# A change to a kernel

A Trainium2 kernel in raw Bass. Each change is traced through the code before it is run; then its result is given, and at the end why.

## The inputs

From the reference program:

~~~python
kernel_name = 'mk_decoder_preln_d1_seqx_r8_77fd4f'
~~~

The reference program's inputs, by name, type and shape:

~~~text
x: float32 [8, 128, 128]
ctx_1024: float32 [8, 128, 128]
mask_Bx1xSxS2_bk1: bool [8, 1, 128, 128]
L0_attn_Wq_w: float32 [128, 128]
L0_attn_Wq_b: float32 [128]
L0_attn_Wk_w: float32 [128, 128]
L0_attn_Wk_b: float32 [128]
L0_attn_Wv_w: float32 [128, 128]
L0_attn_Wv_b: float32 [128]
L0_attn_convq_w: float32 [128, 128, 3]
L0_attn_convq_b: float32 [128]
L0_attn_convk_w: float32 [128, 128, 3]
L0_attn_convk_b: float32 [128]
L0_attn_qproj_w: float32 [128, 256]
L0_attn_qproj_b: float32 [128]
L0_attn_kproj_w: float32 [128, 256]
L0_attn_kproj_b: float32 [128]
L0_attn_tau1_w: float32 [256, 1, 3]
L0_attn_tau1_b: float32 [256]
L0_attn_tau2_w: float32 [16, 256, 1]
L0_attn_tau2_b: float32 [16]
L0_attn_del1_w: float32 [256, 1, 3]
L0_attn_del1_b: float32 [256]
L0_attn_del2_w: float32 [16, 256, 1]
L0_attn_del2_b: float32 [16]
L0_attn_out_w: float32 [128, 128]
L0_attn_out_b: float32 [128]
L0_xattn_Wq: float32 [128, 128]
L0_xattn_bq: float32 [128]
L0_xattn_Wk: float32 [128, 128]
L0_xattn_bk: float32 [128]
L0_xattn_Wv: float32 [128, 128]
L0_xattn_bv: float32 [128]
L0_xattn_Wo: float32 [128, 128]
L0_xattn_bo: float32 [128]
L0_ffn_router_w: float32 [64, 128]
L0_ffn_e_bias: float32 [64]
L0_ffn_Wg: float32 [64, 128, 64]
L0_ffn_Wu: float32 [64, 128, 64]
L0_ffn_Wd: float32 [64, 64, 128]
L0_ffn_SWg: float32 [128, 128]
L0_ffn_SWu: float32 [128, 128]
L0_ffn_SWd: float32 [128, 128]
~~~

## The kernel

This version passes the check below. Parts that the changes do not touch are left out, as marked.

~~~python
from contextlib import ExitStack
import concourse.bass as bass
from concourse import mybir
F32 = mybir.dt.float32
F32R = mybir.dt.float32r
F16 = mybir.dt.float16
BF16 = mybir.dt.bfloat16
I32 = mybir.dt.int32
U8 = mybir.dt.uint8
ALU = mybir.AluOpType
ACT = mybir.ActivationFunctionType
AX = mybir.AxisListType
P = 128
B = 8
T = B * P
H, DK = 16, 8
G = 4
J = H // G
HALF = T // 2
E, I = 64, 64
PAIRS = E * I // P
GE = 8
TOP_GROUPS, TOP_K = 4, 8
ROUTE_SCALE = 2.5
EPS = 1e-5
STEPS = 2 * B
S_MAX = 2 * G
Q_PARTS, K_PARTS = (0, 1, 0), (0, 0, 1)
PER_HALF = PAIRS + 1
UNITS = 2 * PER_HALF
LAG = 3
RING = 5
ROWS = 4
FIRST = 4
PIECES = 6
EARLY_PAIRS = 17
PAIR_LOADS = {8: (5, 6, 7, 8, 9), 11: (10,), 12: (11, 12), 13: (13, 14, 15), 14: (16, 17), 15: (18, 19, 20)}
SCALE = DK ** -0.5
MASKED = -1e15 / SCALE
TAKEN = -3e38
RSQRT_MAGIC = 1597463007.0
PACK_A = dict(ident=P, cq=3 * P, qp1T=P, qp2T=P, cqb=1, qpb=1, ck=3 * P, kp1T=P, kp2T=P, ckb=1, kpb=1,
              wqT=P, wkT=P, tau1=6, tau1b=2, del1=6, del1b=2, tau2T=32, del2T=32, bq=1, bk=1, tau2b=1,
              wvT=P, bv=P, bo=P, del2b=H, woT=P)
FOLD_LAST = "kpb"
PACK_B = dict(wq=P, wk=P, wv=P, wo=P, bq=1, bk=1, bv=P, bo=P, routerT=E, e_bias=E)
def columns(pack):
    at, out = 0, {}
    for name, n in pack.items():
        out[name] = (at, at + n)
        at += n
    return out, at
def decoder_layer(nc, x, ctxT, mask, pack_a, pack_b, w3, rowsd, outT):
    cols_a, n_a = columns(PACK_A)
    cols_b, n_b = columns(PACK_B)
    with ExitStack() as ctx:
        def sb(name, shape, dt=F32):
            return ctx.enter_context(nc.sbuf_tensor(name, shape, dt))
        def sem(name):
            return ctx.enter_context(nc.semaphore(name))
        bank = [ctx.enter_context(nc.psum_tensor(f"bank{i}", [P, 512], F32)) for i in range(8)]
        split_rows = nc.dram_tensor("split_rows", (3, P, 3, T), F32, kind="Internal").ap()
        kept = cols_a["ident"][1]
        SPREAD = 2 * FIRST - 2
        pa = sb("pa", [P, n_a])
        pb = sb("pb", [P, n_b])
        A = lambda name: pa[:, cols_a[name][0]:cols_a[name][1]]
        Bw = lambda name: pb[:, cols_b[name][0]:cols_b[name][1]]
        ident = A("ident")
        ring = sb("ring", [P, RING, 3, P])
        xres = sb("xres", [P, B, P])
        xnT = sb("xnT", [P, B, P + 2])
        qin = sb("qin", [P, B, P + 2])
        kin = sb("kin", [P, B, P + 2])
        ctxs = sb("ctxs", [P, B, P])
        xn = sb("xn", [P, B, P])
        maskb = sb("maskb", [P, B, P], BF16)
        identb = sb("identb", [P, P], BF16)
# ... lines 79 to 104 left out
        qst = by_group("qst")
        kst = [by_group("kst0"), by_group("kst1")]
        kbd = stack_at["kbd"].rearrange("p (s g j t) -> p s g j t", s=2, g=G, j=J)
# ... lines 108 to 113 left out
        rawmax = sb("rawmax", [P, 2, G, J])
# ... lines 115 to 118 left out
        rec = sb("rec", [P, H])
# ... lines 120 to 123 left out
        HB, HE = B // 2, B // 2 * E
# ... lines 125 to 133 left out
        def split_weights(pair):
            flat = stacks[:, PIECES * P * pair:PIECES * P * (pair + 1)]
            return flat.rearrange("p (i m c) -> p i m c", i=2, m=3)
# ... lines 137 to 232 left out
        def chain(eng, step):
            count = [0]
            def link(ins):
                ins.then_inc(step, 1)
                count[0] += 1
                eng.wait_ge(step, count[0])
            return link, count
        def normalise(eng, link, n, lo, hi, fused):
# ... lines 241 to 255 left out
            for b in range(lo, hi):
                eng.tensor_scalar(xn[:, b, :], xres[:, b, :], mv[:, b, 0:1], nwt[:, 1, b:b + 1],
                                  ALU.subtract, ALU.mult).then_inc(xn_ready, 1)
        def normalise_one(eng, link, n, b):
            y, a, vh = (nwt[:, i, b:b + 1] for i in range(1, 4))
            v = nwt[:, 0, b:b + 1]
            eng.wait_ge(stats_ready, B * n + b + 1)
            link(eng.tensor_scalar(v, mv[:, b, 1:2], EPS, None, ALU.add))
            eng.tensor_scalar(vh, mv[:, b, 1:2], EPS, -0.5, ALU.add, ALU.mult)
            link(eng.tensor_scalar(y.bitcast(I32), v.bitcast(I32), -0.5, RSQRT_MAGIC, ALU.mult, ALU.add))
            for _ in range(3):
                link(eng.tensor_scalar(a, vh, y, y, ALU.mult, ALU.mult))
                link(eng.tensor_scalar(y, a, 1.5, y, ALU.add, ALU.mult))
            eng.tensor_scalar(xn[:, b, :], xres[:, b, :], mv[:, b, 0:1], nwt[:, 1, b:b + 1],
                              ALU.subtract, ALU.mult).then_inc(xn_ready, 1)
        def add_bias(eng, bias, lo, hi, done):
            eng.wait_ge(xn_ready, done)
            eng.tensor_tensor(xres[:, lo:hi, :], xres[:, lo:hi, :],
                              bias.unsqueeze(1).broadcast_to([P, hi - lo, P]), ALU.add).then_inc(bias_added, 1)
        def gelu_half(r, b):
            return conv[:, 2 + r, b:b + 4, :] if b < 4 else xn[:, 4 * r:4 * r + 4, :]
        def gelu_of(r, b):
            return gelu_half(r, 4 * (b // 4))[:, b % 4, :]
        def wait(eng, signal, value):
            if not isinstance(value, int) or value > 0:
                eng.wait_ge(signal, value)
        split_unit = {FIRST + i + i // 2: EARLY_PAIRS + i for i in range(PER_HALF - EARLY_PAIRS)}
        load_unit = {n + 7: pair + RING for n, pair in split_unit.items() if pair + RING < PER_HALF}
        def loaded(pair):
            return 16 * (pair // RING + 1)
        def spread_in(n):
            before = n // ROWS - 1 - (1 if n > PER_HALF and n % ROWS == PER_HALF % ROWS else 0)
            return 32 * before + 32
        @block.sync
        def _(sp):
# ... lines 291 to 298 left out
            def load(pair):
                if pair >= RING:
                    sp.wait_ge(wlo_ready, pair + 1 - RING)
                sp.dma_start(ring[:, pair % RING, :, :], w3v[:, pair, :, :]).then_inc(ld_w[pair % RING], 16)
            for pair in range(RING):
                load(pair)
            def put_rows(i, hl, first, parts):
                for m, a in enumerate(parts):
                    sp.dma_start(split_rows[i, :, m, P * first:T],
                                 hl[:, a, first:B, :].bitcast(F32).rearrange("p b t -> p (b t)")).then_inc(rows_put[i], 16)
            def get_rows(i, st, lo, hi, quarters):
                src = split_rows[i].rearrange("(g j d) m t -> j (d m) g t", g=G, j=J)
                for j in quarters:
                    sp.dma_start(st[32 * j + S_MAX:32 * j + 32, :, lo:hi, :].bitcast(F32).rearrange("p g b t -> p g (b t)"),
                                 src[j, :, :, P * lo:P * hi]).then_inc(rows_got[i][lo // 2], 16)
            def get_maxima(lo):
                for j in range(J):
                    sp.dma_start(kst[1][32 * j:32 * j + S_MAX, :, lo:lo + 4, :].bitcast(F32).rearrange("p g b t -> p g (b t)"),
                                 kst[0][32 * j:32 * j + S_MAX, :, 4:B, :].bitcast(F32).rearrange("p g b t -> p g (b t)"))\
                        .then_inc(maxima_got, 16)
# ... lines 319 to 349 left out
            for s in range(1, STEPS):
# ... lines 351 to 353 left out
                elif s < B:
                    sp.wait_ge(rows_got[0][2 if s < 6 else 3], 64)
                else:
                    sp.wait_ge(rows_got[2][b // 4 * 2], 64)
                    sp.wait_ge(maxima_got, 128)
                wait(sp, scored, G * (s - 1))
                for j in range(J):
                    sp.dma_start(kbd[32 * j:32 * j + 32, s % 2, :, j, :].bitcast(F32),
# ... lines 362 to 365 left out
            def coefficient_rows(n):
                c = n // PER_HALF
                sp.wait_ge(gate_scaled, n + 1 - ROWS)
                e0 = 2 * (n - PER_HALF * c) - 2
                for r in range(2):
                    sp.dma_start(spread[I * r:I * r + I, n % ROWS, :, :].rearrange("p b t -> p (b t)"),
                                 rowsd[c, e0 + r:e0 + r + 1, :].broadcast_to([I, HALF])).then_inc(ld_c[n % ROWS], 16)
            def rows_out(c):
                sp.wait_ge(rowsT_copied, c + 1)
                sp.dma_start(rowsd[c, :, :], coef_rows[:, c, :]).then_inc(rows_stored, 16)
                sp.wait_ge(rows_stored, 16 * (c + 1))
# ... lines 377 to 390 left out
        def _(pe):
            def half(t, c, shift=1):
                return t[:, 4 * c:4 * c + 4, shift:shift + P]
            def mm(out, lhsT, rhs, start=True, stop=True):
                return pe.matmul(out, lhsT, rhs, start=start, stop=stop)
            def turn_inputs(n, c, out):
                for b in range(4 * c, 4 * c + 4):
                    pe.wait_ge(xn_ready, B * n + b + 1)
                    last = pe.transpose(out[:, P * (b % 4):P * (b % 4) + P], xn[:, b, :], ident)
                last.then_inc(xT_done, 1)
            def stack(out, m, hl, c, g, signal):
                mm(out[:, :], pick[:, m, g, :], hl[:, 0, 4 * c:4 * c + 4, :], True, False)
                mm(out[:, :], pick[:, m + 1, g, :], hl[:, 1, 4 * c:4 * c + 4, :], False, True).then_inc(signal, 1)
            pe.wait_ge(ld_f, 16)
            for n, (conv_w, proj, bias) in enumerate((("cq", "qp2T", "cqb"), ("ck", "kp2T", "ckb"))):
                for k in range(3):
                    c0 = cols_a[conv_w][0] + P * k
                    mm(bank[2 + n][:, P * k:P * k + P], pa[:, c0:c0 + P], A(proj))
                mm(bank[4][:, n:n + 1], A(proj), A(bias)).then_inc(folded, 1)
            for c in range(2):
                turn_inputs(0, c, bank[c])
# ... lines 412 to 415 left out
            for c in range(2):
                pe.wait_ge(xT_copied, c + 1)
                mm(bank[5 + c][:, :], A("wqT"), half(xnT, c)).then_inc(in_done, 1)
            for c in range(2):
                mm(bank[7 - 7 * c][:, :], A("wkT"), half(xnT, c)).then_inc(in_done, 1)
            pe.wait_ge(fold_copied, 4)
            pe.wait_ge(in_copied, 2)
# ... lines 423 to 437 left out
            for c in range(2):
                mm(bank[1 + c][:, :], Bw("wk"), ctxs[:, 4 * c:4 * c + 4, :]).then_inc(k2_done, 1)
            def values(n, c, out):
                for b in range(4 * c, 4 * c + 4):
                    last = mm(out[:, P * (b % 4):P * (b % 4) + P], xnT[:, b, 1:1 + P] if n == 0 else ctxs[:, b, :],
                              A("wvT") if n == 0 else Bw("wv"))
                last.then_inc(v_done, 1)
# ... lines 445 to 449 left out
            def first_queries(g):
                wait(pe, qst_ready, g - 1)
                stack(bank[5 + g % 2], 0, qhl, 0, g, q_stacked)
            def first_keys(g):
                wait(pe, kst_ready, g - 1)
                stack(bank[7 - 7 * (g % 2)], 2, khl[0], 0, g, k_stacked)
# ... lines 456 to 458 left out
            first_keys(2)
            first_queries(1)
            first_keys(3)
            first_queries(2)
            first_queries(3)
            d0 = cols_a["del2T"][0]
            def delta(lo, hi):
                pe.wait_ge(gelu_done, 6)
                for b in range(lo, hi):
                    for r in range(2):
                        last = mm(bank[7][:, H * b:H * b + H], gelu_of(r, b), pa[:, d0 + H * r:d0 + H * r + H],
                                  r == 0, r == 1)
                last.then_inc(delta_done, hi - lo)
            def second_values(c):
                if c == 0:
                    pe.wait_ge(delta_sum, 2)
                else:
                    pe.wait_ge(v_copied, 3)
                values(1, c, bank[7])
            def scores(s, g):
                n, b = s // B, s % B
                i = G * s + g
                if g == 0 and s == 0:
                    pe.wait_ge(kbd_first_high, 1)
                    pe.wait_ge(kbd_first, 1)
                elif g == 0:
                    pe.wait_ge(kbd_ready[s % 2], 16 * J * ((s + 1) // 2))
                    if s in (4, 6):
                        pe.wait_ge(rows_got[1][s // 2], 64)
                if n == 1 and b % 4 == 0:
                    pe.wait_ge(qst_odd if g % 2 else qst_ready, (0 if g % 2 else G) + 2 * (b // 4) + g // 2 + 1)
                wait(pe, maxed, i - 1)
                out = bank[i % 2]
                if n == 1:
                    pe.matmul(out[:, :].rearrange("p (g k) -> p g k", g=J), identb[:, :],
                              maskb[:, b, :].unsqueeze(1).broadcast_to([P, J, P]), start=True, stop=False)
                mm(out[:, :], qst[:, g, b, :], kbd[:, s % 2, g, :, :], n == 0, True).then_inc(scored, 1)
            def turn_max(s):
                wait(pe, qbd_high, s)
                wait(pe, qbd_ready, s)
                wait(pe, qst_odd, {8: 2, 12: 4}.get(s, 0))
                pe.matmul(bank[5][:, :], identr[:, :], qst[:, :, s % B, :], start=True, stop=False,
                          skip_group_check=True)
                pe.wait_ge(max_split, s + 1)
                pe.matmul(bank[5][:, :].rearrange("p (g t) -> p g t", g=G), negmax[:, :],
                          identr[:, :].unsqueeze(1).broadcast_to([P, G, P]), start=False, stop=True,
                          skip_group_check=True).then_inc(max_turned, 1)
            def scoresT(s, g):
                n, b = s // B, s % B
                i = G * s + g
                if g == 0:
                    pe.wait_ge(qbd_high, s + 1)
                    pe.wait_ge(qbd_ready, s + 1)
                wait(pe, exped, i - 1)
                out = bank[2 + i % 2]
                if n == 1:
                    pe.matmul(out[:, :].rearrange("p (g q) -> p g q", g=J), maskb[:, b, :],
                              identb[:, :].unsqueeze(1).broadcast_to([P, J, P]), start=True, stop=False)
                mm(out[:, :], kst[n][:, g, b, :], qbd[:, s % 2, g, :, :], n == 0, True).then_inc(scoredT, 1)
            def pv(s, g):
                i = G * s + g
                pe.wait_ge(exped, i + 1)
                if g == 0:
                    wait(pe, o_copied, s)
                for j in range(J):
                    last = mm(bank[4][32 * j:32 * j + DK + 1, P * g:P * g + P], vs[s // B][:, s % B, J * g + j, :],
                              probs[:, i % 8, j, :])
                last.then_inc(pv_done, 1)
            def turn_out(s):
                pe.wait_ge(o_copied, s + 1)
                wait(pe, residual, s)
                for g in range(G):
                    last = pe.transpose(bank[6][:, P * g:P * g + P], oT[:, g, :], ident)
                last.then_inc(o_turned, 1)
            def turn_on(s):
                pe.wait_ge(normed, s + 1)
                pe.transpose(bank[6][:, 0:P], on[:, :, :].rearrange("p h d -> p (h d)"), ident)\
                    .then_inc(on_turned, 1)
            def project(s):
                pe.wait_ge(on_copied, s + 1)
                mm(bank[6][:, P:2 * P], onT[:, :], A("woT") if s < B else Bw("wo")).then_inc(projected, 1)
            def second_inputs(c):
                pe.wait_ge(v_copied, 4)
                pe.wait_ge(qst_ready, G + 2 * c)
                turn_inputs(1, c, bank[7])
            def second_queries(c):
                pe.wait_ge(xT_copied, 3 + c)
                mm(bank[7][:, :], Bw("wq"), half(xnT, c)).then_inc(q_done, 1)
            def second_stack(c, g):
                pe.wait_ge(qlo_ready, 3 + c)
                if g == 2:
                    pe.wait_ge(qst_ready, G + 2 * c + 1)
                if g == 3:
                    pe.wait_ge(qst_odd, 2 * c + 1)
                stack(bank[7 - 2 * (g % 2)], 0, qhl, c, g, q_stacked)
            r0, r1 = cols_b["routerT"]
            def router_scores(c, out):
                pe.wait_ge(x3T_ready, c + 1)
                for b in range(4 * c, 4 * c + 4):
                    last = mm(out[:, E * (b % 4):E * (b % 4) + E], xnT[:, b, 1:1 + P], pb[:, r0:r1])
                last.then_inc(logits_done, 1)
# ... lines 560 to 649 left out
            def accumulate_residual(b):
                pe.wait_ge(residual, B + b + 1)
                pe.matmul(bank[b // 4][:, P * (b % 4):P * (b % 4) + P], xres[:, b, :], ident,
                          start=(b % 4 == 0), stop=False, skip_group_check=True)
            def products(n, of=(0, 1)):
                c, p, pair = n // PER_HALF, n % 2, n % PER_HALF
                xh, xl = xhl[:, 0, HALF * c:HALF * c + HALF], xhl[:, 1, HALF * c:HALF * c + HALF]
                pe.wait_ge(wlo_ready, pair + 1)
                for m in of:
                    freed = gate_scaled if n - 2 < FIRST else h_done
                    out, signal, used = ((bank[2 + p], gate_done, gate_scaled), (bank[4 + p], up_done, freed))[m]
                    wait(pe, used, n + (-1))
                    mm(out[:, :], whi(pair)[:, m, :], xh, True, False)
                    mm(out[:, :], whi(pair)[:, m, :], xl, False, False)
                    mm(out[:, :], wlo(pair)[:, m, :], xh, False, True).then_inc(signal, 1)
            def turn_coefficients(c):
                pe.wait_ge(coef_ready, c + 1)
                for b in range(4):
                    last = pe.transpose(bank[6 - 5 * c][0:E, P * b:P * b + P], coef[:, b, :], ident)
                last.then_inc(rowsT_done, 1)
# ... lines 670 to 676 left out
            project(STEPS - 1)
            pe.wait_ge(maxed, G * STEPS)
            for b in range(4):
                accumulate_residual(b)
            def unit(n):
# ... lines 682 to 709 left out
                if n >= LAG:
# ... lines 711 to 719 left out
                    pe.matmul(acc, wlo(pair)[:, 2, :], hhi[:, w, :], start=False, stop=stop,
                              skip_group_check=True).then_inc(down_done, 1)
                if n == 5:
                    turn_inputs(2, 1, bank[1])
# ... lines 724 to 729 left out
        def _(act):
            def half(t, c, shift=0):
                return t[:, 4 * c:4 * c + 4, shift:shift + P]
            def four(b):
                return bank[b][:, :].rearrange("p (b t) -> p b t", b=4)
            def copy_inputs(n, c, b):
                act.wait_ge(xT_done, 2 * n + c + 1)
                act.activation(half(xnT, c, 1), four(b), ACT.Copy).then_inc(xT_copied, 1)
# ... lines 738 to 746 left out
            def first_tap(n, r, w, bias):
                w0, b0 = cols_a[w][0] + 3 * r, cols_a[bias][0] + r
                act.activation(conv[:, 2 * n + r, :, :], xnT[:, :, 0:P], ACT.Identity,
                               bias=pa[:, b0:b0 + 1], scale=pa[:, w0:w0 + 1]).then_inc(conv_part, 1)
            def biased(dst, n, bias, banks):
                for c in range(2):
                    act.wait_ge(in_done, 2 * n + c + 1)
                    act.activation(half(dst, c, 1), four(banks[c]), ACT.Identity, bias=A(bias)).then_inc(in_copied, 1)
            def high_keys(n, c, b, bias):
                act.activation(half(khl[n][:, 0, :, :], c), four(b), ACT.Identity, bias=bias).then_inc(khi_ready, 1)
            def stacked_keys(n, c, g, b=7):
                act.wait_ge(k_stacked, G * (2 * n + c) + g + 1)
                act.activation(half(kst[n][:, g, :, :], c), four(b), ACT.Identity,
                               bias=key_rows[:, g:g + 1]).then_inc(kst_ready, 1)
            act.wait_ge(ld_a, 16)
            t0 = cols_a["tau2T"][0]
            act.activation(tau2r[:, :, :, :].rearrange("p r h d -> p (r h) d"),
                           pa[:, t0:t0 + 2 * H].unsqueeze(2).broadcast_to([P, 2 * H, DK]), ACT.Copy).then_inc(const_ready, 1)
            act.wait_ge(xT_copied, 2)
            first_tap(0, 0, "tau1", "tau1b")
# ... lines 767 to 781 left out
            def high_queries(c):
                act.wait_ge(q_ready, c + 1)
                act.activation(half(qhl[:, 0, :, :], c), half(qc, c), ACT.Copy).then_inc(qhi_ready, 1)
# ... lines 785 to 796 left out
                stacked_keys(0, 0, g, 7 - 7 * (g % 2))
            act.wait_ge(rows_ready, 3)
            act.wait_ge(kst_ready, G)
            for j in range(2):
                r = slice(32 * j, 32 * j + 32)
                last = act.activation(kbd[r, 0, :, j, :], kst[0][r, :, 0, :].bitcast(F32), ACT.Copy)
            last.then_inc(kbd_first_high, 1)
            act.activation(warm[:, :], xnT[:, 0, 0:1], ACT.Exp).then_inc(exp_loaded, 1)
            def delta_weights(c):
                d = edelta[:, 4 * c:4 * c + 4, :]
                act.wait_ge(delta_sum, c + 1)
                act.wait_ge(halves_ready, 1)
                act.activation(d, d, ACT.Tanh, scale=0.5).then_inc(delta_ready, 1)
                act.wait_ge(delta_ready, 2 * c + 1)
                act.activation(d, d, ACT.Exp, scale=0.5, bias=halves[:, :]).then_inc(delta_ready, 1)
            def copy_o(s):
                act.wait_ge(pv_done, G * s + G)
                wait(act, o_turned, s)
                act.activation(oT[:, :, :].rearrange("p g t -> p (g t)"), bank[4][:, :], ACT.Copy)\
                    .then_inc(o_copied, 1)
            def copy_on(s):
                act.wait_ge(on_turned, s + 1)
                wait(act, projected, s)
                act.activation(onT[:, :], bank[6][:, 0:P], ACT.Copy).then_inc(on_copied, 1)
            def exponential(s, g):
                i = G * s + g
                act.wait_ge(scoredT, i + 1)
                wait(act, pv_done, i - 7)
                act.activation(probs[:, i % 8, :, :].rearrange("p j t -> p (j t)"), bank[2 + i % 2][:, :],
                               ACT.Exp, scale=SCALE).then_inc(exped, 1)
            def queries_with_max(s):
                act.wait_ge(max_turned, s + 1)
                wait(act, scoredT, G * (s - 1))
                for j in range(J - 1 if s < B else 2):
                    r = slice(32 * j, 32 * j + 32)
                    last = act.activation(qbd[r, s % 2, :, j, :], bank[5][r, :].rearrange("p (g t) -> p g t", g=G),
                                          ACT.Copy)
                last.then_inc(qbd_high, 1)
            def expert_inputs(c, b):
                act.wait_ge(xT_done, 4 + c + 1)
                act.activation(half(xnT, c, 1), four(b), ACT.Copy).then_inc(x3T_ready, 1)
                act.activation(xhl[:, 0, HALF * c:HALF * c + HALF].rearrange("p (b t) -> p b t", b=4),
                               four(b), ACT.Copy).then_inc(xhi_ready, 1)
            def router_scores(c):
                act.wait_ge(logits_done, c + 1)
                act.activation(bank[7][:, 0:HE], bank[1][:, 0:HE], ACT.Sigmoid).then_inc(scores_ready, 1)
            def high_weights(pair):
                act.wait_ge(ld_w[pair % RING], loaded(pair))
                act.activation(whi(pair), ring[:, pair % RING, :, :], ACT.Copy).then_inc(whi_ready, 1)
            def second_stacked(c, g):
                act.wait_ge(q_stacked, G * (1 + c) + g + 1)
                act.activation(half(qst[:, g, :, :], c), four(7), ACT.Copy).then_inc(qst_ready, 1)
            for s in range(STEPS + 1):
                inputs, making = {6: 0, 10: 1}.get(s), {7: 0, 11: 1}.get(s)
                if making is not None:
                    act.wait_ge(q_done, 3 + making)
                    act.activation(half(qhl[:, 0, :, :], making), four(7), ACT.Identity, bias=Bw("bq"))\
                        .then_inc(qhi_ready, 1)
                if s < STEPS:
                    queries_with_max(s)
                if s == STEPS - 1:
                    act.wait_ge(logits_done, 1)
                    act.activation(sc[:, 0:HB, :], bank[7][:, 0:HE].rearrange("p (b e) -> p b e", b=HB), ACT.Exp,
                                   scale=-1.0).then_inc(scores_ready, 1)
                if s >= 1:
                    copy_o(s - 1)
                if s in (0, 2):
# ... lines 864 to 901 left out
            def copy_rows(c, b):
                act.wait_ge(rowsT_done, c + 1)
                act.activation(coef_rows[:, c, :], bank[b][0:E, :], ACT.Copy).then_inc(rowsT_copied, 1)
            def high_product(n):
                act.wait_ge(h_done, n + 1)
                wait(act, down_done, n - 3)
                act.activation(hhi[:, n % 4, :].rearrange("p (b t) -> p b t", b=4), hx[n % 4],
                               ACT.Copy).then_inc(hhi_ready, 1)
# ... lines 910 to 915 left out
        def _(dve):
            link, steps = chain(dve, dve_step)
            def stats_of(b):
                link(dve.bn_stats(stats[:, b, :], xres[:, b, :]))
                dve.bn_aggr(mv[:, b, :], stats[:, b, :]).then_inc(stats_ready, 1)
            def half(t, c, shift=0):
                return t[:, 4 * c:4 * c + 4, shift:shift + P]
            def four(b):
                return bank[b][:, :].rearrange("p (b t) -> p b t", b=4)
# ... lines 925 to 942 left out
            def later_taps(n, w):
                for r in range(2):
                    w0 = cols_a[w][0] + 3 * r
                    dve.wait_ge(conv_part, 2 * n + r + 1)
                    y = conv[:, 2 * n + r, :, :]
                    link(dve.scalar_tensor_tensor(out=y, in0=xnT[:, :, 1:1 + P], scalar=pa[:, w0 + 1:w0 + 2],
                                                  in1=y, op0=ALU.mult, op1=ALU.add))
                    dve.scalar_tensor_tensor(out=y, in0=xnT[:, :, 2:2 + P], scalar=pa[:, w0 + 2:w0 + 3],
                                             in1=y, op0=ALU.mult, op1=ALU.add).then_inc(conv_done, 1)
            dve.wait_ge(ld_a, 16)
            dve.wait_ge(xT_copied, 2)
# ... lines 954 to 961 left out
            last.then_inc(picks_ready, 1)
            dve.tensor_copy(identb[:, :], ident).then_inc(dve_step, 1)
            dve.tensor_copy(identr[:, :], ident).then_inc(dve_step, 1)
            steps[0] += 2
            def values(n, c, bias, b0):
                dve.wait_ge(v_done, 2 * n + (c + 1 if n else 2 - c))
                for b in range(4 * c, 4 * c + 4):
                    last = dve.tensor_tensor(
                        vs[n][:, b, :, 0:DK],
                        bank[b0][:, P * (b % 4):P * (b % 4) + P].rearrange("p (h d) -> p h d", h=H),
                        bias.rearrange("p (h d) -> p h d", h=H), ALU.add)
                last.then_inc(v_copied, 1)
            for c in range(2):
                dve.wait_ge(q_done, c + 1)
                dve.wait_ge(tau_ready, c + 1)
                dve.scalar_tensor_tensor(out=half(qc, c), in0=four(5 + c), scalar=foldb[:, 0:1], in1=half(tauT, c),
                                         op0=ALU.add, op1=ALU.mult).then_inc(q_ready, 1)
            def low_queries(n, c):
                dve.wait_ge(qhi_ready, 2 * n + c + 1)
                dve.tensor_tensor(half(qhl[:, 1, :, :], c), half(qc, c), half(qhl[:, 0, :, :], c).bitcast(F32),
                                  ALU.subtract).then_inc(qlo_ready, 1)
            def low_keys(n, c, b, bias):
                dve.wait_ge(khi_ready, 2 * n + c + 1)
                dve.scalar_tensor_tensor(out=half(khl[n][:, 1, :, :], c), in0=four(b), scalar=bias,
                                         in1=half(khl[n][:, 0, :, :], c).bitcast(F32), op0=ALU.add,
                                         op1=ALU.subtract).then_inc(klo_ready, 1)
            dve.wait_ge(fold_copied, 4)
            low_keys(0, 0, 7, foldb[:, 1:2])
            low_queries(0, 0)
            low_keys(0, 1, 0, foldb[:, 1:2])
            low_queries(0, 1)
            dve.wait_ge(ld_b, 16)
            low_keys(1, 0, 1, Bw("bk"))
            for g in range(G):
                dve.wait_ge(q_stacked, g + 1)
                dve.tensor_copy(half(qst[:, g, :, :], 0), four(5 + g % 2)).then_inc(qst_ready, 1)
            dve.wait_ge(kst_ready, G)
            for j in range(2, J):
                r = slice(32 * j, 32 * j + 32)
                last = dve.tensor_copy(kbd[r, 0, :, j, :], kst[0][r, :, 0, :].bitcast(F32))
            last.then_inc(kbd_first, 1)
            low_keys(1, 1, 2, Bw("bk"))
            def maximum(s, g):
                i = G * s + g
                dve.wait_ge(scored, i + 1)
                dve.tensor_reduce(rawmax[:, s % 2, g, :].unsqueeze(2), bank[i % 2][:, :].rearrange("p (j k) -> p j k", j=J),
                                  AX.X, ALU.max, negate=True).then_inc(maxed, 1)
            def split_max(s):
                dve.wait_ge(maxed, G * s + G)
                wait(dve, max_turned, s)
                cols = negmax[:, :].rearrange("p (j m c) -> p m j c", j=J, c=2)[:, 0:G, :, :]
                link(dve.tensor_copy(cols[:, :, :, 0:1], rawmax[:, s % 2, :, :].unsqueeze(3)))
                dve.tensor_tensor(cols[:, :, :, 1:2], rawmax[:, s % 2, :, :].unsqueeze(3),
                                  cols[:, :, :, 0:1].bitcast(F32), ALU.subtract).then_inc(max_split, 1)
            def queries_with_max(s):
                dve.wait_ge(max_turned, s + 1)
                wait(dve, scoredT, G * (s - 1))
                for j in range(J - 1 if s < B else 2, J):
                    r = slice(32 * j, 32 * j + 32)
                    last = dve.tensor_copy(qbd[r, s % 2, :, j, :], bank[5][r, :].rearrange("p (g t) -> p g t", g=G))
                last.then_inc(qbd_ready, 1)
            def norm(s):
                dve.wait_ge(o_turned, s + 1)
                o = bank[6][:, :].rearrange("p (h c) -> p h c", h=H)
                link(dve.reciprocal(rec[:, :].unsqueeze(2), o[:, :, DK:DK + 1]))
                wait(dve, on_turned, s)
                dve.tensor_tensor(on[:, :, :], o[:, :, 0:DK], rec[:, :].unsqueeze(2).broadcast_to([P, H, DK]),
                                  ALU.mult).then_inc(normed, 1)
            def add_residual(s):
                b = s % B
                dve.wait_ge(projected, s + 1)
                dve.wait_ge(bias_added, 1 if s < B else 2 + b // 4)
                dve.tensor_tensor(xres[:, b, :], xres[:, b, :], bank[6][:, P:2 * P], ALU.add).then_inc(residual, 1)
                dve.wait_ge(residual, s + 1)
                stats_of(b)
            def note(ins):
                ins.then_inc(dve_step, 1)
                steps[0] += 1
            NG = HB * GE
            def router_space(*spaces):
                spaces = [list(space) for space in spaces]
                def scratch(n):
                    space = next(space for space in spaces if space[1] + n <= space[2])
                    space[1] += n
                    return space[0][:, space[1] - n:space[1]]
                pairs = lambda w: scratch(NG * w).rearrange("p (n e) -> p n e", e=w)
                biased = scratch(HE)
                a4, b4 = pairs(4), pairs(4)
                rounds = [(w, [pairs(w) for _ in range(4)]) for w in (2, 1)]
                gs, rank, wsum = scratch(NG).rearrange("p (b g) -> p b g", g=GE), scratch(NG), scratch(HB)
                return biased, a4, b4, rounds, gs, rank, wsum
# ... lines 1053 to 1055 left out
            def first_sigmoids():
                dve.wait_ge(scores_ready, 1)
                link(dve.tensor_scalar(sc[:, 0:HB, :], sc[:, 0:HB, :], 1.0, None, ALU.add))
                link(dve.reciprocal(sc[:, 0:HB, :], sc[:, 0:HB, :]))
            def score_with_bias(c):
                dve.wait_ge(scores_ready, c + 1)
                link(dve.tensor_tensor(router[c][0].rearrange("p (b e) -> p b e", b=HB), sc[:, 0:HB, :],
                                       Bw("e_bias").unsqueeze(1).broadcast_to([P, HB, E]), ALU.add))
            by_eight = lambda c: router[c][0].rearrange("p (n e) -> p n e", e=GE)
            def first_maxima(c):
                s8 = by_eight(c)
                link(dve.tensor_tensor(router[c][1], s8[:, :, 0:4], s8[:, :, 4:8], ALU.max))
            def first_minima(c):
                s8 = by_eight(c)
                link(dve.tensor_tensor(router[c][2], s8[:, :, 0:4], s8[:, :, 4:8], ALU.min))
            def first_round(c):
                first_maxima(c)
                first_minima(c)
            def round_of(c, i):
                _, a4, b4, rounds, _, _, _ = router[c]
                hi, lo = (a4, b4) if i == 0 else (rounds[0][1][0], rounds[0][1][3])
                width, parts = rounds[i]
                return (hi[:, :, 0:width], hi[:, :, width:2 * width], lo[:, :, 0:width], lo[:, :, width:2 * width], *parts)
            def least_high(c, i):
                h0, h1, l0, l1, nh, t1, t2, nl = round_of(c, i)
                note(dve.tensor_tensor(t1, h0, h1, ALU.min))
            def greatest_low(c, i):
                h0, h1, l0, l1, nh, t1, t2, nl = round_of(c, i)
                note(dve.tensor_tensor(t2, l0, l1, ALU.max))
            def new_high(c, i):
                h0, h1, l0, l1, nh, t1, t2, nl = round_of(c, i)
                link(dve.tensor_tensor(nh, h0, h1, ALU.max))
            def new_low(c, i):
                h0, h1, l0, l1, nh, t1, t2, nl = round_of(c, i)
                link(dve.tensor_tensor(nl, t1, t2, ALU.max))
            def later_round(c, i):
                least_high(c, i)
                greatest_low(c, i)
                new_high(c, i)
                new_low(c, i)
            def sum_groups(c):
                rounds, gs = router[c][3:5]
                hi, lo = rounds[1][1][0], rounds[1][1][3]
                link(dve.tensor_tensor(gs, hi[:, :, 0].rearrange("p (b g) -> p b g", g=GE),
                                       lo[:, :, 0].rearrange("p (b g) -> p b g", g=GE), ALU.add))
            flat_f = lambda t: t.rearrange("p b g f -> p b (g f)")
            above = gcmp[:, 0, :, :, :]
            def find_above(c):
                gs = router[c][4]
                other = gs.unsqueeze(2).broadcast_to([P, HB, GE, GE])
                own = gs.unsqueeze(3).broadcast_to([P, HB, GE, GE])
                note(dve.tensor_tensor(above, other, own, ALU.is_gt))
            def find_equal(c):
                gs = router[c][4]
                other = gs.unsqueeze(2).broadcast_to([P, HB, GE, GE])
                own = gs.unsqueeze(3).broadcast_to([P, HB, GE, GE])
                link(dve.tensor_tensor(equal[c], other, own, ALU.is_equal))
            def find_lower(c):
                dve.wait_ge(ones_ready, 2 + GE)
                lowb = low[:, :, :].rearrange("p g f -> p (g f)").unsqueeze(1).broadcast_to([P, HB, GE * GE])
                link(dve.tensor_tensor(flat_f(lower[c]), flat_f(equal[c]), lowb, ALU.mult))
            def add_lower(c):
                link(dve.tensor_tensor(flat_f(above), flat_f(above), flat_f(lower[c]), ALU.add))
            def rank_groups(c):
                find_lower(c)
                add_lower(c)
            def mask_groups(c):
                rank = router[c][5]
                link(dve.tensor_reduce(rank, above.rearrange("p b g f -> p (b g) f"), AX.X, ALU.add))
                link(dve.scalar_tensor_tensor(out=masked[:, :, :].rearrange("p b (g e) -> p (b g) e", g=GE),
                                              in0=rank.unsqueeze(2).broadcast_to([P, NG, E // GE]),
                                              scalar=TOP_GROUPS - 0.5, in1=by_eight(c), op0=ALU.is_lt, op1=ALU.mult))
            def find_eight(c):
                for b in range(HB):
                    dve.max(top8[:, b, :], masked[:, b, :]).then_inc(dve_step, 1)
                steps[0] += HB
                dve.wait_ge(dve_step, steps[0])
            def take_eight(c):
                for b in range(HB):
                    dve.match_replace(replaced[:, b, :], top8[:, b, :], masked[:, b, :], TAKEN).then_inc(dve_step, 1)
                steps[0] += HB
                dve.wait_ge(dve_step, steps[0])
            def keep_scores(c):
                wait(dve, rowsT_done, c)
                scores = sc[:, 0:HB, :] if c == 0 else second_scores.rearrange("p (b e) -> p b e", b=HB)
                link(dve.scalar_tensor_tensor(out=coef[:, :, :], in0=replaced[:, :, :], scalar=TAKEN / 2,
                                              in1=scores, op0=ALU.is_lt, op1=ALU.mult))
            def sum_scores(c):
                wsum = router[0][6] if c == 0 else second_sum
                link(dve.tensor_reduce(wsum, coef[:, :, :], AX.X, ALU.add))
                link(dve.tensor_scalar(wsum, wsum, 1e-20, None, ALU.add))
                link(dve.reciprocal(wsum, wsum))
            def coefficients(c):
                wsum = router[0][6] if c == 0 else second_sum
                dve.scalar_tensor_tensor(out=coef[:, :, :], in0=coef[:, :, :], scalar=ROUTE_SCALE,
                                         in1=wsum.unsqueeze(2).broadcast_to([P, HB, E]), op0=ALU.mult,
                                         op1=ALU.mult).then_inc(coef_ready, 1)
            def cells(space, at, width):
                return space[:, at:at + NG * width].rearrange("p (n e) -> p n e", e=width), at + NG * width
# ... lines 1155 to 1176 left out
            def second_bias():
                dve.wait_ge(scores_ready, 2)
                for lo, out in ((0, low_s), (4, high_s)):
                    eighths = second_scores.rearrange("p (b g e) -> p b g e", b=HB, g=GE)[:, :, :, lo:lo + 4]
                    bias = Bw("e_bias").rearrange("p (g e) -> p g e", g=GE)[:, :, lo:lo + 4]
                    link(dve.tensor_tensor(out.rearrange("p (b g) e -> p b g e", b=HB), eighths,
                                           bias.unsqueeze(1).broadcast_to([P, HB, GE, 4]), ALU.add))
            def second_maxima():
                note(dve.tensor_tensor(low_a, low_s[:, :, 0:2], high_s[:, :, 0:2], ALU.max))
                link(dve.tensor_tensor(high_a, low_s[:, :, 2:4], high_s[:, :, 2:4], ALU.max))
            def second_minima():
                note(dve.tensor_tensor(low_b, low_s[:, :, 0:2], high_s[:, :, 0:2], ALU.min))
                link(dve.tensor_tensor(high_b, low_s[:, :, 2:4], high_s[:, :, 2:4], ALU.min))
            def second_losers():
                note(dve.tensor_tensor(least, low_a, high_a, ALU.min))
                link(dve.tensor_tensor(greatest, low_b, high_b, ALU.max))
            def second_highs():
                note(dve.tensor_tensor(high_p, low_a[:, :, 0:1], high_a[:, :, 0:1], ALU.max))
                link(dve.tensor_tensor(high_k, low_a[:, :, 1:2], high_a[:, :, 1:2], ALU.max))
            def second_nexts():
                note(dve.tensor_tensor(next_p, least[:, :, 0:1], greatest[:, :, 0:1], ALU.max))
                link(dve.tensor_tensor(next_k, least[:, :, 1:2], greatest[:, :, 1:2], ALU.max))
            def second_finals():
                note(dve.tensor_tensor(least_p, high_p, high_k, ALU.min))
                link(dve.tensor_tensor(greatest_k, next_p, next_k, ALU.max))
            def second_tops():
                note(dve.tensor_tensor(top_p, high_p, high_k, ALU.max))
                link(dve.tensor_tensor(next_top, least_p, greatest_k, ALU.max))
            def second_sums():
                note(dve.tensor_tensor(sums_p, top_p, next_top, ALU.add))
                link(dve.tensor_tensor(sums_k, top_p, next_top, ALU.add))
            others = sums_p[:, :, 0].rearrange("p (b g) -> p b g", g=GE).unsqueeze(2).broadcast_to([P, HB, GE, GE])
            owns = sums_k[:, :, 0].rearrange("p (b g) -> p b g", g=GE).unsqueeze(3).broadcast_to([P, HB, GE, GE])
            def second_above():
                note(dve.tensor_tensor(above, others, owns, ALU.is_gt))
            def second_equals():
                link(dve.tensor_tensor(second_equal, others, owns, ALU.is_equal))
            def second_lower():
                lowb = low[:, :, :].rearrange("p g f -> p (g f)").unsqueeze(1).broadcast_to([P, HB, GE * GE])
                link(dve.tensor_tensor(flat_f(second_equal), flat_f(second_equal), lowb, ALU.mult))
            def second_places():
                link(dve.tensor_tensor(flat_f(above), flat_f(above), flat_f(second_equal), ALU.add))
            def second_ranks():
                link(dve.tensor_reduce(second_rank, above.rearrange("p b g f -> p (b g) f"), AX.X, ALU.add))
            def second_masks():
                groups = masked[:, :, :].rearrange("p b (g e) -> p (b g) e", g=GE)
                for lo, part in ((0, low_s), (4, high_s)):
                    link(dve.scalar_tensor_tensor(out=groups[:, :, lo:lo + 4],
                                                  in0=second_rank.unsqueeze(2).broadcast_to([P, NG, 4]),
                                                  scalar=TOP_GROUPS - 0.5, in1=part, op0=ALU.is_lt, op1=ALU.mult))
            def second_stacked(c, g):
                dve.wait_ge(q_stacked, G * (1 + c) + g + 1)
                dve.tensor_copy(half(qst[:, g, :, :], c), four(5)).then_inc(qst_odd, 1)
            dve.wait_ge(rows_ready, 3)
            dve.wait_ge(ones_ready, 2)
            def delta_bias(c):
                dve.wait_ge(delta_done, 4 * c + 4)
                dve.tensor_tensor(edelta[:, 4 * c:4 * c + 4, :],
                                  bank[7][:, 4 * H * c:4 * H * c + 4 * H].rearrange("p (b h) -> p b h", b=4),
                                  A("del2b").unsqueeze(1).broadcast_to([P, 4, H]), ALU.add).then_inc(delta_sum, 1)
            for g in range(G):
                maximum(0, g)
            split_max(0)
            delta_bias(0)
            for s in range(STEPS + 1):
# ... lines 1242 to 1247 left out
                if ahead and not early:
                    c = 0 if s == 7 else 1
                    dve.wait_ge(qhi_ready, 3 + c)
                    dve.scalar_tensor_tensor(out=half(qhl[:, 1, :, :], c), in0=four(7), scalar=Bw("bq"),
                                             in1=half(qhl[:, 0, :, :], c).bitcast(F32), op0=ALU.add,
                                             op1=ALU.subtract).then_inc(qlo_ready, 1)
                if s < STEPS:
                    queries_with_max(s)
# ... lines 1256 to 1295 left out
            def early_product(n):
                p = n % 2
                dve.wait_ge(silu_done, n + 1)
                dve.wait_ge(up_done, n + 1)
                dve.tensor_tensor(hx[n], sg[:, 4 * p:4 * p + 4, :], four(4 + p), ALU.mult).then_inc(gate_scaled, 1)
                if n == 0:
                    dve.wait_ge(gate_scaled, 1)
                    dve.memset(warm[:, :], 0.0).then_inc(h_done, 1)
            def early_coefficients(n):
                dve.wait_ge(gate_scaled, n + 1)
                dve.wait_ge(coefb_done, n)
                dve.tensor_tensor(hx[n], hx[n], four(6 + n % 2), ALU.mult).then_inc(h_done, 1)
            early_product(0)
            find_eight(0)
# ... lines 1310 to 1318 left out
            def scale_gate(n):
                p = n % 2
                gate, out = four(2 + p), scaled[:, 4 * p:4 * p + 4, :]
                dve.wait_ge(silu_done, n + 1)
                if n % PER_HALF == 0:
                    dve.tensor_copy(out, gate).then_inc(gate_scaled, 1)
                else:
                    dve.wait_ge(ld_c[n % ROWS], spread_in(n))
                    dve.tensor_tensor(out, gate, spread[:, n % ROWS, :, :], ALU.mult).then_inc(gate_scaled, 1)
            def unit(n):
                p = n % 2
                scale_gate(n)
                dve.wait_ge(gate_scaled, n + 1)
                dve.wait_ge(up_done, n + 1)
                wait(dve, hlo_ready, n - 3)
                dve.tensor_tensor(hx[n % 4], scaled[:, 4 * p:4 * p + 4, :], four(4 + p), ALU.mult).then_inc(h_done, 1)
                if n == UNITS - 1:
                    dve.wait_ge(hhi_ready, UNITS)
                    dve.tensor_tensor(hlo[:, n % 4, :].rearrange("p (b t) -> p b t", b=4), hx[n % 4],
                                      hhi[:, n % 4, :].bitcast(F32).rearrange("p (b t) -> p b t", b=4),
                                      ALU.subtract).then_inc(last_hlo, 1)
            for n in range(FIRST, UNITS):
                unit(n)
# ... lines 1342 to 1382 left out
        def _(pool):
            for t in (xnT, qin, kin):
                pool.memset(t[:, :, 0:1], 0.0).then_inc(pads_ready, 1)
                pool.memset(t[:, :, P + 1:P + 2], 0.0).then_inc(pads_ready, 1)
            pool.memset(kbd[:, :, :, :, :].bitcast(F32), 0.0).then_inc(rows_ready, 1)
            pool.memset(pick[:, :, :, :].bitcast(F32), 0.0).then_inc(rows_ready, 1)
            pool.memset(vs[0][:, :, :, DK:DK + 1], 1.0).then_inc(ones_ready, 1)
# ... lines 1390 to 1396 left out
            pool.memset(qbd[:, :, :, :, :].bitcast(F32), 0.0).then_inc(rows_ready, 1)
            pool.memset(qst[:, :, 4:B, :].bitcast(F32), 0.0).then_inc(qst_cleared, 1)
            pool.wait_ge(ld_a, 16)
            pool.wait_ge(kbd_first, 1)
            add_bias(pool, A("bo"), 0, B, B)
            pool.wait_ge(ld_mask, 16)
            pool.wait_ge(max_split, 1)
            pool.tensor_scalar(maskb[:, :, :], masku[:, :, :], MASKED, None, ALU.mult).then_inc(mask_ready, 1)
            pool.wait_ge(mask_ready, 1)
            pool.wait_ge(k_done, 2)
# ... lines 1407 to 1410 left out
            for c in range(2):
                v0 = vs[0][:, 4 * c:4 * c + 4, :, :].rearrange("p b h d -> p (b h) d")
                pool.wait_ge(delta_ready, 2 * c + 2)
                wait(pool, max_split, 4 * c)
                pool.tensor_tensor(v0, v0, edelta[:, 4 * c:4 * c + 4, :].rearrange("p b h -> p (b h)").unsqueeze(2)
                                   .broadcast_to([P, 4 * H, DK + 1]), ALU.mult).then_inc(values_scaled, 1)
            pool.wait_ge(exped, G)
            pool.wait_ge(qbd_ready, 1)
            pool.wait_ge(bias_added, 1)
            pool.tensor_copy(sel[:, :, :], ident[0:E, 0:SPREAD].unsqueeze(2).broadcast_to([E, SPREAD, I])).then_inc(sel_ready, 1)
            pool.wait_ge(sel_ready, 1)
            def normalise_again(c):
                normalise(pool, link, 1, 4 * c, 4 * c + 3, False)
                normalise_one(pool, link, 1, 4 * c + 3)
                add_bias(pool, Bw("bo"), 4 * c, 4 * c + 4, B + 4 * c + 4)
            def low_inputs(c):
                pool.wait_ge(xhi_ready, c + 1)
                pool.wait_ge(x3T_ready, c + 1)
                pool.tensor_tensor(xhl[:, 1, HALF * c:HALF * c + HALF].rearrange("p (b t) -> p b t", b=4),
                                   xnT[:, 4 * c:4 * c + 4, 1:1 + P],
                                   xhl[:, 0, HALF * c:HALF * c + HALF].bitcast(F32).rearrange("p (b t) -> p b t", b=4),
                                   ALU.subtract).then_inc(xlo_ready, 1)
            def low_weights(pair):
                pool.tensor_tensor(wlo(pair), ring[:, pair % RING, :, :], whi(pair).bitcast(F32),
                                   ALU.subtract).then_inc(wlo_ready, 1)
            def early_weights(pair):
                pool.wait_ge(ld_w[pair % RING], loaded(pair))
                pool.tensor_copy(whi(pair), ring[:, pair % RING, :, :]).then_inc(whi_early, 1)
                pool.wait_ge(whi_early, pair + 1)
                low_weights(pair)
# ... lines 1441 to 1461 left out
            def unit(n):
                pool.wait_ge(hhi_ready, n + 1)
                pool.tensor_tensor(hlo[:, n % 4, :].rearrange("p (b t) -> p b t", b=4), hx[n % 4],
                                   hhi[:, n % 4, :].bitcast(F32).rearrange("p (b t) -> p b t", b=4),
                                   ALU.subtract).then_inc(hlo_ready, 1)
                if n - 1 in split_unit:
                    pair = split_unit[n - 1]
                    pool.wait_ge(whi_ready, pair + 1 - EARLY_PAIRS)
                    low_weights(pair)
                if n == 6:
                    low_inputs(1)
            for n in range(UNITS - 1):
                unit(n)
def kernel(**inputs):
# ... lines 1476 to 1514 left out
    args = [nc.dram_tensor(k, v.shape, mybir.dt.from_np(v.dtype), kind="ExternalInput").ap() for k, v in arrays.items()]
    outT = nc.dram_tensor("outT", (P, T), F32, kind="ExternalOutput").ap()
    rowsd = nc.dram_tensor("coefficient_rows", (2, E, HALF), F32, kind="Internal").ap()
# ... lines 1518 to 1521 left out
~~~

## The check

Each version is built for the chip and then run in the instruction-level simulator with its race detector on. The run must end, and the outputs must be finite and agree with the reference within bounds. A version can fail by a data race, a semaphore race, a deadlock, NaN or inf, wrong values, a read of memory that it has not written, or a refusal by the build. The simulator fills memory that was never written with NaN and refuses most reads of bytes that still belong to an earlier tile.

## Change 1, to the kernel above

~~~diff
--- before.py
+++ after.py
@@ -1004,8 +1004,14 @@
             def maximum(s, g):
                 i = G * s + g
                 dve.wait_ge(scored, i + 1)
-                dve.tensor_reduce(rawmax[:, s % 2, g, :].unsqueeze(2), bank[i % 2][:, :].rearrange("p (j k) -> p j k", j=J),
-                                  AX.X, ALU.max, negate=True).then_inc(maxed, 1)
+                if s < B:
+                    dve.tensor_reduce(rawmax[:, s % 2, g, :].unsqueeze(2), bank[i % 2][:, :].rearrange("p (j k) -> p j k", j=J),
+                                      AX.X, ALU.max, negate=True).then_inc(maxed, 1)
+                else:
+                    for j in range(J):
+                        ins = dve.tensor_tensor_reduce(bank[i % 2][:, P * j:P * j + P], bank[i % 2][:, P * j:P * j + P], maskb[:, s % B, :],
+                                                 1.0, -3e38, ALU.add, ALU.max, rawmax[:, s % 2, g, j:j + 1])
+                    ins.then_inc(maxed, 1)
             def split_max(s):
                 dve.wait_ge(maxed, G * s + G)
                 wait(dve, max_turned, s)
~~~

### Trace

1. The single hunk rewrites `maximum(s, g)`. For `s < B` the old `tensor_reduce` with `negate=True` stays. For `s >= B`, four `tensor_tensor_reduce` calls (j = 0..3) each read and overwrite `bank[i % 2][:, P*j:P*j+P]`, read `maskb[:, s % B, :]` (BF16), and put a maximum into `rawmax[:, s % 2, g, j:j+1]`. `maxed` is incremented once, on the last call.

2. Counts. `maxed` still gains 1 per (s, g): 4 per step, 64 over 16 steps. `split_max(8)` waits for 4·8+4 = 36, and the tail `pe.wait_ge(maxed, G * STEPS)` for 64. Each is met as before, since `i` and G are untouched. No deadlock or semaphore race follows.

3. Shapes. At s = 8, g = 0: i = 32, bank 0, column ranges 0:128, 128:256, 256:384, 384:512. `rawmax` is `[P, 2, G, J]`; four 1-column outputs fill the 4 cells that the old reduce filled at slot 0, g 0. At s = 15, g = 3: i = 63, bank 1, slot 1. All are in range.

4. Operand rules. PSUM is read by one tensor input only (`in0`); `maskb` and `rawmax` are SBUF. The Trainium skill, on PSUM, allows a Vector instruction one PSUM tensor input and 4-byte writes; the banks are F32. Operands start at partition 0, so no quadrant mismatch. Output and `in0` are the same range exactly, not shifted. Whether the builder accepts this argument order is not printed.

5. Does the new write to the bank collide with the tensor engine? `scores` for i + 2 has `wait(pe, maxed, i - 1)` in its own numbering: the matmul for i = 34 waits for `maxed` 33, given by the fourth call of i = 32. The first three calls precede it on the Vector queue, which is strict FIFO; the printed code also signals several Vector writes with `last.then_inc`. The next matmul into the bank uses `start=True`, so the overwritten data cannot be accumulated onto. Closed by that wait.

6. Who orders `maskb` before the Vector read? The Pool writes it with `mask_ready`. The Vector engine gains no wait of its own. For n == 1, `scores` reads `maskb[:, b, :]` on the tensor engine before the matmul that increments `scored`, and `dve.wait_ge(scored, i + 1)` follows it. The ordering is transitive, provided the tensor engine waits on `mask_ready` in lines left out, which its existing read already needs.

7. Is the mask applied in the right layout? `identb` as lhsT with `maskb[:, b, :]` moving gives out[q, k] = maskb[q, b, k], the same layout as the new add. The tensor engine's add stays, so the mask counts twice in the maximum. Unmasked keys add 0; masked ones sit near twice `MASKED`. The maximum over any row with an unmasked key is unchanged. The altered bank is not the source of probabilities: those come from `scoresT` in banks 2 and 3.

8. Is the sign kept? The old reduce stores −max. The new call shows no negation, so `rawmax` holds +max for s ≥ 8. `split_max` copies it to `negmax`, `turn_max` adds it to the transposed queries, and the exponent becomes SCALE·(score + max).

9. Does that alter the output? The term is constant per query and head. `pv` carries a ones column (DK + 1), and `norm` divides by `o[:, :, DK:DK + 1]`, so a common factor exp(2·SCALE·max) cancels. Finite results need 2·SCALE·max below about 88. SCALE is 0.354; queries and keys are projections of 8 elements per head, and with ordinary weights scaled scores reach about 5, so exponents near 10. The weights' scale is not printed.

10. A fully masked row would have max near 2·MASKED, all exponentials 0, and 0 times infinity in `norm`. Whether the drawn mask has such a row is not printed. A row with one open key keeps a positive sum.

11. Same-engine hazard: `split_max` reads `rawmax` after `dve.wait_ge(maxed, G * s + G)`, so the accumulator outputs have landed. Rewriting the slot at s + 2 follows its old reader through `max_split`, which `turn_max(s)` waits for, and `max_turned`, which `queries_with_max(s)` waits for.

12. Weighing: orders and counts close. The lost negation is a real alteration, yet softmax's shift cancels it unless exponents overflow or a row is wholly masked. The riskiest new access is the in-place bank write, closed by `wait(pe, maxed, i - 1)`. The forecast is a narrow pass; NaN from a masked row and a build refusal are the alternatives.

Verdict before the run: it passes the check (chance of passing: 56 in 100).

### Result

The version produced NaN or inf.

~~~text
NonfiniteError: rec has 16384 nonfinite elements, 100%
~~~

## Trying a fix

Step 8 found the lost sign and step 9 the overflow; step 7's doubled mask is mended. The 16384 elements are `rec` broadcast to 128·16·8 for `on`. Infinite sums are a guess. A repair must negate in `split_max` and mask once, in the Vector add, with a wait.

~~~diff
--- before.py
+++ after.py
@@ -490,8 +490,5 @@
                 wait(pe, maxed, i - 1)
                 out = bank[i % 2]
-                if n == 1:
-                    pe.matmul(out[:, :].rearrange("p (g k) -> p g k", g=J), identb[:, :],
-                              maskb[:, b, :].unsqueeze(1).broadcast_to([P, J, P]), start=True, stop=False)
-                mm(out[:, :], qst[:, g, b, :], kbd[:, s % 2, g, :, :], n == 0, True).then_inc(scored, 1)
+                mm(out[:, :], qst[:, g, b, :], kbd[:, s % 2, g, :, :], True, True).then_inc(scored, 1)
             def turn_max(s):
                 wait(pe, qbd_high, s)
@@ -1009,4 +1006,5 @@
                                       AX.X, ALU.max, negate=True).then_inc(maxed, 1)
                 else:
+                    dve.wait_ge(mask_ready, 1)
                     for j in range(J):
                         ins = dve.tensor_tensor_reduce(bank[i % 2][:, P * j:P * j + P], bank[i % 2][:, P * j:P * j + P], maskb[:, s % B, :],
@@ -1017,7 +1015,9 @@
                 wait(dve, max_turned, s)
                 cols = negmax[:, :].rearrange("p (j m c) -> p m j c", j=J, c=2)[:, 0:G, :, :]
-                link(dve.tensor_copy(cols[:, :, :, 0:1], rawmax[:, s % 2, :, :].unsqueeze(3)))
-                dve.tensor_tensor(cols[:, :, :, 1:2], rawmax[:, s % 2, :, :].unsqueeze(3),
-                                  cols[:, :, :, 0:1].bitcast(F32), ALU.subtract).then_inc(max_split, 1)
+                sign = 1.0 if s < B else -1.0
+                link(dve.tensor_scalar(cols[:, :, :, 0:1], rawmax[:, s % 2, :, :].unsqueeze(3), sign, None, ALU.mult))
+                dve.scalar_tensor_tensor(out=cols[:, :, :, 1:2], in0=rawmax[:, s % 2, :, :].unsqueeze(3), scalar=sign,
+                                         in1=cols[:, :, :, 0:1].bitcast(F32), op0=ALU.mult,
+                                         op1=ALU.subtract).then_inc(max_split, 1)
             def queries_with_max(s):
                 dve.wait_ge(max_turned, s + 1)
~~~

The second half again subtracts its maximum, and a wholly masked row gets the same single mask in the maximum and in `scoresT`, so the exponentials stay finite. `max_split`, `maxed` and `dve_step` keep their counts; `mask_ready` comes from the Pool well before step 8. The risks are the argument meaning of `tensor_tensor_reduce`, which nothing printed confirms, and a build limit on the two reshaped split operands. A pass is likelier than not. Chance of passing: 77 in 100.

The patched version passed the check.

The pass confirms that restoring the sign and adding the mask once cure the fault; the patched version was not run on a chip. No run tested the hunks alone, so neither half nor the new `mask_ready` wait is proven needed. Step 9 did not find an overflow: it says "exponents near 10". "Infinite sums" is a guess about values that were not printed. The patch gives up the mask matmul in `scores`, and keeps the Vector add. The try's "must" is too strong there: the mask matmul alone would also count the mask once.

## Why change 1 failed

Any shift that is constant over a row cancels as long as neither its exponentials nor their sum overflow and its largest exponentials do not underflow. Minus the maximum of the same masked scores that `scoresT` forms ensures that for every row; that is arithmetic from the code. Before the change, `negate=True` gave the sign and the one mask matmul in `scores` matched the one in `scoresT`.

Which value made `rec` nonfinite was not printed. A plain infinite sum has reciprocal 0, which is finite, so it does not fit. A zero sum gives inf directly: in a wholly masked row the exponent is about SCALE·3·MASKED = -3e15, so every probability is 0. At 100% that would need every query row of the one step that was read to be wholly masked, which is not printed either.

Both halves matter for such a row: with the sign alone restored, its exponent would be near +1e15. The arithmetic is the same on a chip, which would be harmed too.

The trace in hindsight. Step 8 found the lost sign and step 7 the doubled mask, both real. Step 10 named one possible outcome, "all exponentials 0", but set it aside because the drawn mask is not printed, and step 12 ranked it below a pass.

Step 9 is the weak turn: "a common factor exp(2·SCALE·max) cancels" was tested only against overflow, with a guessed score of "about 5". Cancellation also needs sums that do not underflow.

The printed code gave the warning: `MASKED = -1e15 / SCALE` is finite, so a wholly masked row survives only because the subtracted maximum cancels it. The change broke that twice, by the sign and by the count of masks.

The in-place bank write of step 5 remains in the patched version and passes.

To carry over. When a softmax's maximum is computed by a new instruction, check that its sign and its number of mask additions match the scores it shifts, and run a wholly masked row through to the reciprocal.
